# A change to a kernel

A Trainium2 kernel in raw Bass. Each change is traced through the code before it is run; then its result is given, and at the end why.

## The inputs

From the reference program:

~~~python
kernel_name = 'mk_seq_preln_d1_jaxref_r4_43890f'
_drawn_inputs = setup_inputs
def setup_inputs(seed: int=0):
    np.random.seed(seed)
    _w = jnp.asarray
    def _L0_attn_setup():
        import jax, jax.numpy as jnp
        import numpy as np
        HEADS = 32
        key = jax.random.key(seed)
        ks = jax.random.split(key, 5)
        H = 1024
        B, S = (2, 512)
        w_scale = 1.0 / np.sqrt(H)
        return {'x': jax.random.normal(ks[0], (B, S, H), dtype=jnp.float32), 'attn_qkvw': jax.random.normal(ks[1], (H, 3 * H), dtype=jnp.float32) * w_scale, 'attn_qkvb': jax.random.normal(ks[2], (3 * H,), dtype=jnp.float32) * 0.02, 'attn_ow': jax.random.normal(ks[3], (H, H), dtype=jnp.float32) * w_scale, 'attn_ob': jax.random.normal(ks[4], (H,), dtype=jnp.float32) * 0.02}
    _L0_attn_in = _L0_attn_setup()
    def _L0_ffn_setup():
        import jax, jax.numpy as jnp
        import numpy as np
        D = 1024
        F = 2752
        B, S = (4, 512)
        key = jax.random.key(seed)
        k_x, k_g, k_u, k_d = jax.random.split(key, 4)
        scale = 0.02
        return {'x': jax.random.normal(k_x, (B, S, D), dtype=jnp.float32), 'W_gate': jax.random.normal(k_g, (F, D), dtype=jnp.float32) * scale, 'W_up': jax.random.normal(k_u, (F, D), dtype=jnp.float32) * scale, 'W_down': jax.random.normal(k_d, (D, F), dtype=jnp.float32) * scale}
    _L0_ffn_in = _L0_ffn_setup()
    _d = {'L0_attn_x': _L0_attn_in['x'], 'L0_attn_attn_qkvw': _L0_attn_in['attn_qkvw'], 'L0_attn_attn_qkvb': _L0_attn_in['attn_qkvb'], 'L0_attn_attn_ow': _L0_attn_in['attn_ow'], 'L0_attn_attn_ob': _L0_attn_in['attn_ob'], 'L0_ffn_W_gate': _L0_ffn_in['W_gate'], 'L0_ffn_W_up': _L0_ffn_in['W_up'], 'L0_ffn_W_down': _L0_ffn_in['W_down']}
    _x0 = _d['L0_attn_x']
    _d['L0_attn_x'] = jax.random.normal(jax.random.fold_in(jax.random.key(seed), 1), (2, 1024, 1024), dtype=_x0.dtype)
    del _x0
    return _d
def setup_inputs(seed=0):
    import zlib
    import numpy as np
    out = dict(_drawn_inputs(seed))
    spreads = {}
    factors = {'L0_attn_attn_qkvb': 2.756, 'L0_attn_attn_ob': 2.815}
    for name, (base, spread) in spreads.items():
        noise = np.random.default_rng([zlib.crc32(name.encode()), seed]).standard_normal(out[name].shape)
        drawn = base * np.exp(spread * noise) if base else spread * noise
        out[name] = jnp.asarray(drawn.astype(out[name].dtype))
    for name, factor in factors.items():
        out[name] = (out[name] * factor).astype(out[name].dtype)
    return out
~~~

## The kernel

This version passes the check below. Parts that the changes do not touch are left out, as marked.

~~~python
import concourse.bass as bass
from concourse import mybir
from contextlib import ExitStack
B, S, H, HEADS, HD, F = 2, 1024, 1024, 32, 32, 2752
P = 128
KT = H // P
TT = S // P
NF = (F + P - 1) // P
FL = F - (NF - 1) * P
GH = 8
NG = HEADS // GH
ALL = B * HEADS
VW = 66
NPU = 5
LAG = 3
LEAD = 48
PACE = 3
AHEAD = 11
EPS = 1e-5
SCALE = HD ** -0.5
POOL_PL = (1, 4, 7, 10, 13)
NU = NF - 1
CH = NF // 2
DP = TT // 2 * B
AHEAD_G = 5
RING = 7
NW = 3 * NG
FIRST = [(0,), (1,), (2, 3), (4, 5), (6, 7)]
PARTS = [[(0, 0)], [(1, 1), (0, 1), (0, 0)], [(1, 1), (0, 1)], [(0, 1), (0, 0)], [(1, 1), (0, 1), (0, 0), (1, 0)], [(1, 0)], [(1, 1)]]
TAKEN = [0, 2, 4, 6, 8, 9, 10, 11, 11]
PLACE = [(0, 1, 2, 3, 4, 5, 6), (1, 2, 4, 0, 3, 6, 5)]
def schedule():
    steps, made, later, clock = [], {}, [], [0]
    def step(*s):
        steps.append(s)
        made[s] = clock[0]
    def defer(units, *s):
        later.append([units, s])
    follow = {}
    def due():
        clock[0] += 1
        for d in later:
            d[0] -= 1
        for d in [d for d in later if d[0] <= 0]:
            later.remove(d)
            step(*d[1])
            for units, s in follow.get(d[1][0], lambda *a: ())(*d[1][1:]):
                defer(units, *s)
    def until(*s):
        while s not in made:
            due()
# ... lines 52 to 68 left out
    def paired(n, i):
        for m in (2 * i, 2 * i + 1):
            for g in range(2):
                step("tr", n, m, g)
        step("e", n, i)
    def transposed(n, t):
        for g in range(2):
            step("tr", n, t, g)
            step("trh", n, t, g)
            step("trl", n, t, g)
    def norm(i):
        step("norm", i)
        for t in FIRST[i]:
            if t + 4 < TT:
                step("xload", t + 4)
    loads = [0]
    def loaded(i):
        while loads[0] <= min(i, B * NW - 1):
            n = loads[0]
            if n:
                until("wlo", n - 1, 3)
            step("wload", n)
            for q in range(4):
                defer(5 + (4 if n > 2 else 1) * q, "whi", n, q)
            loads[0] += 1
    groups = []
    def bank(rest=1):
        while len(groups) >= 2 and clock[0] < made.get(groups[-2], clock[0]) + rest:
            yield None
    def past(g):
        while g >= 2 and ("ctx", GH * (g - 1) - 1, TT - 1, 1) not in made:
            yield None
    def v_group(g):
        loaded(3 * g + 1)
        until("wlo", 3 * g, 3)
        yield from past(g)
        for t in range(TT):
            yield from v_tile(g, t)
        loaded(3 * g + 2)
    def v_tile(g, t):
        yield from bank()
        for k in range(KT):
            step("v", g, t, k)
            if k == KT - 1:
                groups.append(("vl", g, t))
                defer(2, "vh", g, t)
            yield 1.5
# ... lines 116 to 148 left out
    def turned(t):
        while ("nready", 1, t) not in made:
            yield None
        for g in range(2):
            yield from bank(2)
            step("tr", 1, t, g)
            groups.append(("trl", 1, t, g))
            defer(1, "trh", 1, t, g)
            yield 2
        if t + 5 < TT:
            defer(2, "nload", 1, t + 5)
    def second_batch():
        defer(5, "nload", 1, 4)
        yield from turned(2)
        loaded(NW + 1)
        yield from past(NG)
        for t in range(TT):
            yield from v_tile(NG, t)
            if t + 3 < TT:
                yield from turned(t + 3)
        loaded(NW + 2)
        yield from qk_chunk(KT, 0)
        yield from qk_chunk(KT, 1)
# ... lines 172 to 225 left out
    def background():
        for b in range(B):
            if b:
                yield from second_batch()
            for c in range(1, KT):
                if c % 2 == 0:
                    yield from v_group(NG * b + c // 2)
                yield from qk_chunk(KT * b + c, 0)
                yield from qk_chunk(KT * b + c, 1)
        yield from project(0)
    def run(steps_of):
        for _ in steps_of:
            due()
    def load_stack(j):
        if j < ALL:
            while ("qk", j // 4, 1, 1, KT - 1) not in made:
                more()
            for what in range(2):
                for half in range(2):
                    until("qkst", j // 4, what, half)
            step("stack", j)
    def scores(j, t, half):
        step("a", j, t, half)
        if t == TT - 1 and half == 1:
            step("mm", j)
            defer(2, "mrow", j)
# ... lines 252 to 281 left out
    def target(s):
        for (s0, w0), (s1, w1) in zip(marks, marks[1:]):
            if s <= s1:
                return w0 + (w1 - w0) * (s - s0) / (s1 - s0)
        return 1e9
    bg, spent = background(), 0
    def more():
        nonlocal spent
        w = next(bg)
        if w is None:
            due()
        else:
            spent += w
        return w
    def fill(s):
        nonlocal spent
        most = spent + 6
        while spent < min(target(s) + 4, most):
            w = next(bg, None)
            if w is None:
                break
            spent += w
# ... lines 304 to 314 left out
    def context(j, t, half):
        if t == 0 and half == 0:
            while ("v", j // GH, TT - 1, KT - 1) not in made:
                more()
            until("vl", j // GH, TT - 1)
        step("ctx", j, t, half)
        if t == TT - 1:
            step("u", j, half)
            if half == 1:
                defer(2, "ust", j)
                if j % 4 == 3:
                    sums.append(j // 4)
    def inverse(c):
        until("ust", 4 * c + 3)
        step("zin", c)
        defer(6 if c < B * KT - 1 else 4, "zinv", c)
# ... lines 331 to 378 left out
def products(u):
    return 3 if u % NF == NU else 7
def operands(u):
    return 2 if u % NF == NU else 7
def feed_forward(step):
# ... lines 384 to 386 left out
    follow = {}
    def then(u, q, *steps):
        follow.setdefault((u, q), []).extend(steps)
    for m in range(3, 7):
# ... lines 391 to 395 left out
        if i < 3:
            then(2 + 2 * i, 5, ("nload", 3, 2 * i + 2), ("nload", 3, 2 * i + 3))
    for m, at_, hi, lo in ((0, (NU - 1, 1), (NU - 1, 3), (NU - 1, 4)), (1, (NU - 1, 2), (NU - 1, 4), (NU - 1, 5)),
                           (2, (NU - 1, 4), (NU - 1, 6), (NU, 0)), (3, (NU, 0), (NU, 0), (NU, 0)), (4, (NU, 1), (NF, 0), (NF, 0)),
                           (5, (NU, 1), (NF, 1), (NF, 2)), (6, (NU, 2), (NF, 1), (NF, 1))):
        then(*at_, ("bload", 1, m))
        then(*hi, ("bhi", 1, m))
        then(*lo, ("blo", 1, m))
    late = B * NF
    for v in range(2):
        then(late - 5, 2 * v, ("hin", v))
        then(late - 4, 2 * v, ("hsp", v))
    for f, at_ in enumerate([(late - 2, 1)] * 4 + [(late - 2, 2)] * 4 + [(late - 2, 4)] * 3):
        then(*at_, ("tload", f))
    for f, at_ in enumerate([(late - 2, q) for q in (3, 3, 4, 4, 5, 5, 6, 6)] + [(late - 1, 0), (late - 1, 0), (late - 1, 1)]):
        then(*at_, ("tsp", f))
# ... lines 412 to 448 left out
    down(step)
def down(step):
    visits = 7 * DP
    step("hin", 2)
    for v in range(visits):
        q, j = divmod(v, DP)
        if v + 2 < visits:
            step("hsp", v + 2)
        if q < 6:
            for f in range(TAKEN[j], TAKEN[j + 1]):
                step("tload", CH * (q + 1) + f)
                if len(PARTS[q + 1]) > 1:
                    step("tadd", CH * (q + 1) + f)
            for f in range(TAKEN[j - 1], TAKEN[j]) if j else ():
                step("tsp", CH * (q + 1) + f)
        for block in {2: "x", 4: "zu", 5: "y"}.get(q, ""):
            step("yin", block, j)
            step("yadd", block, j)
        step("y", v)
        if q == 4 and j:
            step("out", "z", j - 1)
        if q == 5:
            step("out", *("yx"[0], j - 1) if j else ("z", DP - 1))
            if j > 1:
                step("out", "x", j - 2)
        if q == 6:
            step("out", *[("x", DP - 2), ("x", DP - 1)][j] if j < 2 else ("u", j - 2))
            if j == 0:
                step("out", "y", DP - 1)
        if v + 3 < visits:
            step("hin", v + 3)
    for j in range(DP - 2, DP):
        step("out", "u", j)
def of_v(g, t):
    return g * TT + t + 1
def of_qk(c, what, half):
    return (c * 2 + what) * 2 + half + 1
def of_tile(j, t, half):
    return (j * TT + t) * 2 + half + 1
def of_split(i):
    return 4 * (i + 1)
def of_part(c, half):
    return 2 * c + half + 1
def of_tr(n, t, g):
    return (n * TT + t) * 2 + g + 1
def of_norm(n, t):
    return n * TT + t + 1
def of_rstd(n, i=0):
    return i + 1 if n == 0 else len(FIRST) + n
def of_o(n, half):
    return 2 * n + half + 1
def of_product(u, q):
    return u // NF * (7 * NU + 3) + u % NF * 7 + q + 1
def of_operand(u, q):
    return u // NF * (7 * NU + 2) + u % NF * 7 + q + 1
def of_sum(u, n):
    return u // NF * (7 * NU + 2) + u % NF * 7 + n + 1
def of_weights(u, n):
    return u // NF * 4 * NU + u % NF * 4 + n + 1
def of_hidden(u, half):
    return 2 * u + (half if u % NF < NU else 1 - half) + 1
def of_block(b, m):
    return 2 * (7 * b + m + 1)
def of_block_of(b, q):
    return of_block(b, PLACE[b].index(q))
def of_down(q, j, n=0):
    return (0, 0, DP, 2 * DP, 4 * DP, 5 * DP, 6 * DP)[q] + (2 * j + n if q == 3 else j) + 1
def of_combined(m):
    q, f = divmod(m, CH)
    return sum(CH * (len(p) - 1) for p in PARTS[:q]) + (f + 1) * (len(PARTS[q]) - 1)
def of_y_part(block, j):
    return {"x": j, "z": DP + 2 * j, "u": DP + 2 * j + 1, "y": 3 * DP + j}[block] + 1
def of_pair(n, i):
    return 4 * (4 * (n - 2) + i + 1)
def on_pool(n):
    return n % 16 in POOL_PL and n // 16 < ALL - 1
def pool_lows(n):
    heads = min(n // 16, ALL - 1)
    return heads * len(POOL_PL) + (sum(m < n % 16 for m in POOL_PL) if heads < ALL - 1 else 0)
class Line:
    def __init__(self, engine, sems):
        self.engine, self.sems, self.passed = engine, sems, {}
    def wait_ge(self, name, n):
        if n > self.passed.get(name, 0):
            self.passed[name] = n
            self.engine.wait_ge(self.sems[name], n)
SEMS = ["d_const", "d_w", "g_wh", "v_wl", "p_tr", "a_xh", "v_xl", "v_st", "v_var", "a_sd", "v_rq", "v_n", "d_s", "v_ss",
# ... lines 536 to 542 left out
def program(nc, x, wqkv, bqkv, wo, bo, wgu, wt, wd, ident, out):
    f32, f32r = mybir.dt.float32, mybir.dt.float32r
    ALU, ACT, AX = mybir.AluOpType, mybir.ActivationFunctionType, mybir.AxisListType
    ctx = ExitStack()
    with ctx:
        s = {name: ctx.enter_context(nc.semaphore(name)) for name in SEMS}
        ps = [ctx.enter_context(nc.psum_tensor(f"ps{i}", [P, 512], f32)) for i in range(8)]
        def sb(name, shape, dt=f32):
            return ctx.enter_context(nc.sbuf_tensor(name, shape, dt))
        base = -(-nc.sbuf_base // 32) * 32
# ... lines 553 to 564 left out
        def at(name, kb, shape, dt=f32, start=None):
            return nc.alloc_sbuf_tensor_at(name, shape, dt, offset=(zone if start is None else start) + int(1024 * kb))
# ... lines 567 to 588 left out
        xr = [at(f"xr{i}", (145, 149, 44)[i], [P, H]) for i in range(3)]
        oraw = [at(f"oraw{i}", (32, 16)[i], [P, KT, 256]) for i in range(2)]
        bo_b = at("bo_b", 141, [P, H])
        eb = at("eb", 48, [P, 7, 4, P])
        bq = [(72, None), (88, None), (104, None)] + [(16 * i, base) for i in range(4)]
        bh = [at(f"bh{q}", kb, [P, 4, 512], f32r, start) for q, (kb, start) in enumerate(bq)]
        bl = [at(f"bl{q}", kb + 8, [P, 4, 512], f32r, start) for q, (kb, start) in enumerate(bq)]
        braw = [at(f"braw{q}", kb + 8, [P, 4, 512], f32, start) for q, (kb, start) in enumerate(bq)]
        whole = [at(f"whole{q}", kb, [P, 4, 512]) for q, kb in enumerate((80, 96, 112, 120, 128, 48, 56))]
# ... lines 598 to 606 left out
        tl = [at(f"tl{i}", kb + 2, [P, 512], f32r, start) for i, (kb, start) in enumerate(tq)]
        traw = [at(f"traw{i}", kb + 2, [P, 512], f32, start) for i, (kb, start) in enumerate(tq)]
        tt = [[at(f"tt{i}_{n}", kb, [P, 512], f32, start) for n, (kb, start) in enumerate(places)]
              for i, places in enumerate([[(56, base), (58, base), (60, base)], [(62, base), (128, None), (130, None)]])]
        sh = [at(f"sh{i}", (48, 59, 136)[i], [P, CH, P], f32r) for i in range(3)]
        sl_ = [at(f"sl{i}", (53.5, 64.5, 141.5)[i], [P, CH, P], f32r) for i in range(3)]
        sraw = [at(f"sraw{i}", (53.5, 64.5, 141.5)[i], [P, CH, P]) for i in range(3)]
        blocks = {n: [at(f"block_{n}{j}", kb + 2 * j, [P, 512]) for j in range(DP)] for n, kb in zip("xuyz", (72, 0, 16, 32))}
        yb = [at(f"yb{i}", (70, 132, 134, 153)[i], [P, 512]) for i in range(4)]
        def internal(name, shape):
            return nc.dram_tensor(name, shape, f32, kind="Internal").ap()
        q_d = internal("q_d", (2, B * H, S))
# ... lines 619 to 621 left out
        r_d = internal("r_d", (ALL, S))
        n_d = internal("n_d", (2, B * H, S))
        y_d = internal("y_d", (B, S, H))
        b_d = internal("b_d", (P, 7, 4, 512))
        a_d = internal("a_d", (B, 7, P, CH, S // 2))
        plan = schedule()
        def halves(half):
            return slice(512 * half, 512 * half + 512)
        def tile_of(t):
            return slice(P * t, P * t + P)
        def tile_at(m):
            return 4 * (m % 2) + m // 2
        def tr_bank(n, t, g):
            return ps[4 * (n - 2) + 2 * (t % 2) + g]
        def last_use(u, q):
            return of_product(u, q if u % NF < NU else q + 1)
        split_order = [(u, q) for u in range(B * NF) for q in range(operands(u))]
        def ring_free(n):
            return last_use(*split_order[n - RING]) if n >= RING else 0
        def bank_read(n):
            b, r = divmod(n, 7 * NU + 3)
            u, q = b * NF + min(r // 7, NU), r - 7 * min(r // 7, NU)
            if q == 0:
                return "a_x", u + 1
            return "v_po", of_sum(u, q - 1 if q < 3 or u % NF == NU else q)
        def gu_operand(u, q):
            raw, (s0, s1) = graw[u % 2], gs[u % 2]
            if u % NF == NU:
                return raw[:, 0, 4 * q:4 * q + 4, :]
            return (raw[:, 0, 0:4, :], s1[:, :, :], raw[:, 1, 0:4, :], s0[:, :, :], raw[:, 1, 4:8, :], raw[:, 0, 4:8, :], s1[:, :, :])[q]
        def block_raw(b, m):
            return (braw if b else whole)[PLACE[b][m]]
        def parts_of(n, i):
            return [eb[:, q, :, :] if n == 3 else whole[q][:, :, tile_of(i)] for q in range(7)]
        def block_free(b, q):
            return of_product(NF * b - 2, q) if q in (1, 2, 4) else of_product(NF * b - 1, {0: 0, 3: 1, 6: 1, 5: 2}[q])
        def slice_free(m):
            u = B * NF - 1
            return of_product(u - 1, (1, 1, 1, 1, 2, 2, 2, 2, 4, 4, 4)[m]) if m < CH else of_product(u, 2)
        def slice_loads(m):
            return sum(len(PARTS[q]) for q in range(m // CH % 2, m // CH + 1, 2))
        def slice_temps(m):
            return tt[(m - CH) % 2]
        def down_read(v):
            q, j = divmod(v, DP)
            return ("v_dp", of_down(q, j, 1)) if q else ("a_dx", j + 1)
        def pe_program(e):
            pe = Line(e, s)
            freed, groups = {}, 0
            a_free, scored = [("v_mx", 0), ("v_mx", 0)], 0
            def product3(dst, ah, al, bh, bl, k, last):
                e.matmul(dst, ah, bh, start=(k == 0), stop=False)
                e.matmul(dst, al, bh, start=False, stop=False)
                return e.matmul(dst, ah, bl, start=False, stop=last)
            for what, *at_ in plan:
                if what == "tr":
# ... lines 678 to 689 left out
                    else:
                        bk, src = tr_bank(n, t, g), turn[n][t]
                        if t >= 2:
                            pe.wait_ge("a_e", of_pair(n, t // 2 - 1))
                            pe.wait_ge("v_e", of_pair(n, t // 2 - 1))
                        elif n == 2:
                            pe.wait_ge("a_ph", of_tile(ALL - 1, TT - 1, 1))
# ... lines 697 to 774 left out
                elif what == "o":
                    n, half, k = at_
                    sl, z = n % 3, halves(half)
                    if k == 0:
                        nb = groups % 2
                        groups += 1
                        pe.wait_ge(f"d_ct{sl}", 32 * (n // 3 + 1))
                        pe.wait_ge("v_ol", 8 * (half + 1))
                        pe.wait_ge(*freed[nb])
# ... lines 784 to 787 left out
                elif what == "g":
# ... lines 789 to 791 left out
                    if n >= 4:
                        pe.wait_ge(*bank_read(n - 4))
                    else:
                        pe.wait_ge("a_e", of_pair(2, 3))
                        pe.wait_ge("v_e", of_pair(2, 3))
                    if u % NF < NU:
                        terms = [(q, q)]
                    else:
                        terms = [[(0, 0)], [(0, 3), (1, 6)], [(1, 5)]][q]
                    for i, (w, x_) in enumerate(terms):
                        r = of_operand(u, w)
                        pe.wait_ge("v_gl", r)
                        pe.wait_ge("v_bl", of_block_of(b, x_))
                        sl = (r - 1) % RING
                        for k in range(4):
                            m = product3(bk[:, :], gh[sl][:, k, :], gl[sl][:, k, :], bh[x_][:, k, :], bl[x_][:, k, :], 4 * i + k,
                                         4 * i + k == 4 * len(terms) - 1)
                    m.then_inc(s["p_g"], 1)
                elif what == "y":
                    v, = at_
                    q, j = divmod(v, DP)
                    bk = ps[v % 8]
                    if v >= 8:
                        pe.wait_ge(*down_read(v - 8))
                    elif v < 4:
                        for n in range(1, 5):
                            pe.wait_ge(*bank_read(of_product(B * NF - 1, 2) - n))
                    else:
                        pe.wait_ge("a_e", of_pair(3, 3))
                        pe.wait_ge("v_e", of_pair(3, 3))
                    pe.wait_ge("v_sl", v + 1)
                    for f in range(CH):
# ... lines 824 to 828 left out
        def act_program(e):
            act = Line(e, s)
            for what, *at_ in plan:
# ... lines 832 to 891 left out
                elif what == "ohi":
# ... lines 893 to 896 left out
                    act.wait_ge("p_v", of_v(B * NG - 1, TT - 1))
                    e.activation(xh[:, k, z], oraw[i % 2][:, k, :], ACT.Copy).then_inc(s["a_oh"], 1)
                elif what == "e":
                    n, i = at_
                    part = parts_of(n, i)
                    if n == 3:
                        act.wait_ge("v_bl", of_block(0, 6))
                        act.wait_ge("d_bs", 16 * i)
                    for q, m, g in ((0, 0, 0), (5, 0, 1), (2, 1, 0), (6, 1, 1)):
                        act.wait_ge("p_tr", of_tr(n, 2 * i + m, g))
                        src = tr_bank(n, m, g)[:, :].rearrange("p (k c) -> p k c", k=4)
                        e.activation(part[q], src, ACT.Copy).then_inc(s["a_e"], 1)
                elif what == "bhi":
                    b, m = at_
                    q = PLACE[b][m]
                    if b:
                        act.wait_ge(f"d_b{q}", 16)
                        act.wait_ge("p_g", block_free(b, q))
                    else:
                        act.wait_ge("v_e", of_pair(2, 3))
                        act.wait_ge("p_o", of_o(B * TT - 1, 1) if q >= 3 else 0)
                    for i in range(2):
                        z = slice(2 * i, 2 * i + 2)
                        e.activation(bh[q][:, z, :], block_raw(b, m)[:, z, :], ACT.Copy).then_inc(s["a_bh"], 1)
                elif what == "gsp":
                    u, q = at_
# ... lines 923 to 949 left out
                elif what == "hsp":
                    v, = at_
                    act.wait_ge(f"d_h{v % 3}", 16 * (v // 3 + 1))
                    e.activation(sh[v % 3][:, :, :], sraw[v % 3][:, :, :], ACT.Copy).then_inc(s["a_sh"], 1)
                elif what == "tsp":
                    m, = at_
                    a = m % (2 * CH)
                    act.wait_ge(f"d_t{a}", 16 * slice_loads(m))
                    if len(PARTS[m // CH]) > 1:
                        act.wait_ge("g_t", of_combined(m))
                    e.activation(th[a][:, :], traw[a][:, :], ACT.Copy).then_inc(s["a_th"], 1)
                elif what == "y":
                    v, = at_
                    if v < DP:
                        act.wait_ge("p_y", v + 1)
                        act.wait_ge("v_bl", of_block(1, 6))
                        e.activation(blocks["x"][v][:, :], ps[v % 8][:, :], ACT.Copy).then_inc(s["a_dx"], 1)
        def dve_program(e):
            dve = Line(e, s)
            stat = 0
            def reciprocal_root(n, z, i=0):
                nonlocal stat
                v, sd, r, u, q = *(rs[:, i, z] for i in range(4)), rq[:, n, z]
                e.tensor_scalar(v, mv[:, n, z, 1], EPS, None, ALU.add).then_inc(s["v_var"], 1)
                dve.wait_ge("a_sd", of_rstd(n, i))
                e.reciprocal(r, sd).then_inc(s["v_st"], 1)
# ... lines 976 to 984 left out
            for what, *at_ in plan:
# ... lines 986 to 1090 left out
                elif what == "cl":
# ... lines 1092 to 1095 left out
                    bias = bqkv_c[:, 2 * KT + c % KT:2 * KT + c % KT + 1]
                    e.scalar_tensor_tensor(cl[i][:, :], ca[i][:, :], bias, ch[i][:, :], ALU.add, ALU.subtract).then_inc(s["v_cl"], 1)
                elif what == "olo":
                    i, n = at_
                    k, z = slice(2 * n, 2 * n + 2), slice(256 * i, 256 * i + 256)
                    dve.wait_ge("a_oh", i * 4 + n + 1)
                    e.tensor_tensor(xl[:, k, z], oraw[i % 2][:, k, :], xh[:, k, z], ALU.subtract).then_inc(s["v_ol"], 1)
                elif what == "osum":
                    n, half = at_
                    z = halves(half)
                    dve.wait_ge("p_o", of_o(n, half))
                    dve.wait_ge("g_xr", n + 1)
                    e.tensor_tensor(xr[n % 3][:, z], ps[6 + bank_of["o", n, half]][:, :], xr[n % 3][:, z], ALU.add).then_inc(s["v_o"], 1)
                elif what == "e":
                    n, i = at_
                    first = of_pair(n, i) - 4
                    b12, b21, b22 = (tr_bank(n, m, g)[:, :].rearrange("p (k c) -> p k c", k=4) for m, g in ((1, 0), (0, 1), (1, 1)))
                    part = parts_of(n, i)
                    dve.wait_ge("d_bs", 16 * i if n == 3 else 0)
                    dve.wait_ge("p_tr", of_tr(n, 2 * i + 1, 1))
                    dve.wait_ge("a_e", first + 3)
                    e.tensor_tensor(part[3], b12, part[0], ALU.subtract).then_inc(s["v_e"], 1)
                    dve.wait_ge("a_e", first + 4)
                    e.tensor_tensor(part[2], b22, part[2], ALU.subtract).then_inc(s["v_e"], 1)
                    dve.wait_ge("v_e", first + 1)
                    e.tensor_tensor(part[1], b22, part[3], ALU.subtract).then_inc(s["v_e"], 1)
                    dve.wait_ge("v_e", first + 3)
                    e.scalar_tensor_tensor(part[4], b21, -1.0, part[1], ALU.mult, ALU.add).then_inc(s["v_e"], 1)
                elif what == "blo":
                    b, m = at_
                    q = PLACE[b][m]
                    for i in range(2):
                        z = slice(2 * i, 2 * i + 2)
                        dve.wait_ge("a_bh", of_block(b, m) - 1 + i)
                        e.tensor_tensor(bl[q][:, z, :], block_raw(b, m)[:, z, :], bh[q][:, z, :], ALU.subtract).then_inc(s["v_bl"], 1)
                elif what == "gsp":
                    u, q = at_
                    n = of_operand(u, q) - 1
                    dve.wait_ge("a_gh", n + 1)
                    e.tensor_tensor(gl[n % RING][:, :, :], gu_operand(u, q), gh[n % RING][:, :, :], ALU.subtract).then_inc(s["v_gl"], 1)
                elif what == "g":
                    u, q = at_
# ... lines 1138 to 1140 left out
                    bk = ps[(n - 1) % 4]
                    dve.wait_ge("p_g", n)
                    if u % NF == NU:
                        dve.wait_ge("a_x", u + 1)
# ... lines 1145 to 1185 left out
                elif what == "hsp":
                    v, = at_
                    dve.wait_ge("a_sh", v + 1)
                    e.tensor_tensor(sl_[v % 3][:, :, :], sraw[v % 3][:, :, :], sh[v % 3][:, :, :], ALU.subtract).then_inc(s["v_sl"], 1)
                elif what == "tsp":
                    m, = at_
                    a = m % (2 * CH)
                    dve.wait_ge("a_th", m + 1)
                    e.tensor_tensor(tl[a][:, :], traw[a][:, :], th[a][:, :], ALU.subtract).then_inc(s["v_tl"], 1)
                elif what == "y":
                    v, = at_
                    q, j = divmod(v, DP)
                    if q == 0:
                        continue
                    bk = ps[v % 8]
                    x_, u_, y_, z_ = (blocks[n][j] for n in "xuyz")
                    dve.wait_ge("p_y", v + 1)
                    if q == 1:
                        dve.wait_ge("a_dx", j + 1)
                        e.tensor_tensor(u_[:, :], bk[:, :], x_[:, :], ALU.add).then_inc(s["v_dp"], 1)
                    elif q == 2:
                        dve.wait_ge("v_dp", of_down(1, j))
# ... lines 1208 to 1214 left out
                    elif q == 5:
                        dve.wait_ge("g_y", of_y_part("x", j))
                        e.tensor_tensor(x_[:, :], bk[:, :], x_[:, :], ALU.add).then_inc(s["v_dp"], 1)
                    else:
                        dve.wait_ge("g_y", of_y_part("u", j))
# ... lines 1220 to 1299 left out
                        e.tensor_tensor(traw[a][:, :], traw[a][:, :], slice_temps(m)[n - 1][:, :], op).then_inc(s["g_t"], 1)
# ... lines 1301 to 1307 left out
        def sp_program(e):
            sp = Line(e, s)
            def copy(dst, src, name):
                dst, src = (a.bitcast(f32) if a.dtype == f32r else a for a in (dst, src))
                e.dma_start(dst, src).then_inc(s[name], 16)
            for what, *at_ in plan:
# ... lines 1314 to 1457 left out
                    copy(y_d[b, tile_of(t), :], xr[n % 3][:, :], f"d_ys{n % 3}")
                elif what == "bst":
                    n, i = at_
                    sp.wait_ge("a_e", of_pair(n, i))
                    sp.wait_ge("v_e", of_pair(n, i))
                    copy(b_d[:, :, :, tile_of(i)], eb[:, :, :, :], "d_bs")
                elif what == "bload":
                    b, m = at_
                    sp.wait_ge("d_bs", 16 * 4)
                    q = PLACE[b][m]
                    sp.wait_ge("p_g", block_free(b, q))
                    copy(braw[q][:, :, :], b_d[:, q, :, :], f"d_b{q}")
                elif what == "gin":
                    u, = at_
                    if u >= 2:
                        sp.wait_ge("v_gl", of_operand(u - 2, operands(u - 2) - 1))
# ... lines 1474 to 1492 left out
                elif what == "hin":
                    v, = at_
                    q, j = divmod(v, DP)
                    b, i = divmod(j, TT // 2)
                    sp.wait_ge(f"d_a{q}", 16 * CH * (b + 1))
                    if v >= 3:
                        sp.wait_ge("p_y", v - 2)
                    elif v == 2:
                        for a in range(7):
                            sp.wait_ge(f"d_a{a}", 16 * CH * B)
                        sp.wait_ge("p_g", of_product(B * NF - 1, 2))
                    copy(sraw[v % 3][:, :, :], a_d[b, q, :, :, tile_of(i)], f"d_h{v % 3}")
                elif what == "tload":
                    m, = at_
                    q, f = divmod(m, CH)
                    a = m % (2 * CH)
                    if q >= 2:
                        sp.wait_ge("p_y", DP * (q - 1))
                    else:
                        sp.wait_ge("p_g", slice_free(m))
                    if len(PARTS[q]) > 1 and m >= CH + 2:
                        sp.wait_ge("g_t", of_combined(m - 2))
                    for n, (fh, nh) in enumerate(PARTS[q]):
                        to = slice_temps(m)[n - 1] if n else traw[a]
                        copy(to[:, :], wd[tile_of(f + CH * fh), halves(nh)], f"d_t{a}")
# ... lines 1518 to 1523 left out
                elif what == "out":
# ... lines 1525 to 1530 left out
                    copy(out[b, tile_of(i + t), halves(nh)], blocks[block][j][:, :], "d_out")
            sp.wait_ge("d_out", 16 * 4 * DP)
        bank_of = {}
        taken = {"bg": 0, "a": 0}
        for step in plan:
# ... lines 1536 to 1551 left out
def kernel(L0_attn_x, L0_attn_attn_qkvw, L0_attn_attn_qkvb, L0_attn_attn_ow, L0_attn_attn_ob,
# ... lines 1553 to 1559 left out
    def rows_first(w):
        return c(w.reshape(-1, P, KT, P).transpose(0, 3, 2, 1))
# ... lines 1562 to 1573 left out
    args = [nc.dram_tensor(f"in_{n}", a.shape, mybir.dt.from_np(a.dtype), kind="ExternalInput").ap() for n, a in arrays.items()]
    args.append(nc.dram_tensor("out_0", (B, S, H), mybir.dt.float32, kind="ExternalOutput").ap())
# ... lines 1576 to 1579 left out
~~~

## The check

Each version is built for the chip and then run in the instruction-level simulator with its race detector on. The run must end, and the outputs must be finite and agree with the reference within bounds. A version can fail by a data race, a semaphore race, a deadlock, NaN or inf, wrong values, a read of memory that it has not written, or a refusal by the build. The simulator fills memory that was never written with NaN and refuses most reads of bytes that still belong to an earlier tile.

## Change 1, to the kernel above

~~~diff
--- before.py
+++ after.py
@@ -27,8 +27,9 @@
 NW = 3 * NG
 FIRST = [(0,), (1,), (2, 3), (4, 5), (6, 7)]
 PARTS = [[(0, 0)], [(1, 1), (0, 1), (0, 0)], [(1, 1), (0, 1)], [(0, 1), (0, 0)], [(1, 1), (0, 1), (0, 0), (1, 0)], [(1, 0)], [(1, 1)]]
-TAKEN = [0, 2, 4, 6, 8, 9, 10, 11, 11]
-PLACE = [(0, 1, 2, 3, 4, 5, 6), (1, 2, 4, 0, 3, 6, 5)]
+TAKEN = [0, 2, 4, 6, 8, 10, 11, 11, 11]
+PLACE = [(0, 1, 2, 3, 4, 5, 6), (1, 2, 4)]
+WHOLE = (0, 3, 5, 6)
 def schedule():
     steps, made, later, clock = [], {}, [], [0]
     def step(*s):
@@ -396,15 +397,18 @@
         if i < 3:
             then(2 + 2 * i, 5, ("nload", 3, 2 * i + 2), ("nload", 3, 2 * i + 3))
     for m, at_, hi, lo in ((0, (NU - 1, 1), (NU - 1, 3), (NU - 1, 4)), (1, (NU - 1, 2), (NU - 1, 4), (NU - 1, 5)),
-                           (2, (NU - 1, 4), (NU - 1, 6), (NU, 0)), (3, (NU, 0), (NU, 0), (NU, 0)), (4, (NU, 1), (NF, 0), (NF, 0)),
-                           (5, (NU, 1), (NF, 1), (NF, 2)), (6, (NU, 2), (NF, 1), (NF, 1))):
-        then(*at_, ("bload", 1, m))
+                           (2, (NU - 1, 4), (NU - 1, 6), (NU, 0))):
+        then(*at_, ("bload", PLACE[1][m]))
         then(*hi, ("bhi", 1, m))
         then(*lo, ("blo", 1, m))
+    for q, at_ in ((0, (NU, 0)), (3, (NU, 1)), (5, (NU, 2)), (6, (NU, 2))):
+        then(*at_, ("bload", q))
     late = B * NF
     for v in range(2):
         then(late - 5, 2 * v, ("hin", v))
         then(late - 4, 2 * v, ("hsp", v))
+    then(late - 1, 0, ("hin", 2))
+    then(late - 1, 2, ("hsp", 2))
     for f, at_ in enumerate([(late - 2, 1)] * 4 + [(late - 2, 2)] * 4 + [(late - 2, 4)] * 3):
         then(*at_, ("tload", f))
     for f, at_ in enumerate([(late - 2, q) for q in (3, 3, 4, 4, 5, 5, 6, 6)] + [(late - 1, 0), (late - 1, 0), (late - 1, 1)]):
@@ -449,17 +453,16 @@
     down(step)
 def down(step):
     visits = 7 * DP
-    step("hin", 2)
     for v in range(visits):
         q, j = divmod(v, DP)
-        if v + 2 < visits:
+        if 2 < v + 2 < visits:
             step("hsp", v + 2)
         if q < 6:
             for f in range(TAKEN[j], TAKEN[j + 1]):
                 step("tload", CH * (q + 1) + f)
                 if len(PARTS[q + 1]) > 1:
                     step("tadd", CH * (q + 1) + f)
-            for f in range(TAKEN[j - 1], TAKEN[j]) if j else ():
+            for f in range(TAKEN[j - 2], TAKEN[j - 1]) if j > 1 else ():
                 step("tsp", CH * (q + 1) + f)
         for block in {2: "x", 4: "zu", 5: "y"}.get(q, ""):
             step("yin", block, j)
@@ -518,8 +521,10 @@
     return sum(CH * (len(p) - 1) for p in PARTS[:q]) + (f + 1) * (len(PARTS[q]) - 1)
 def of_y_part(block, j):
     return {"x": j, "z": DP + 2 * j, "u": DP + 2 * j + 1, "y": 3 * DP + j}[block] + 1
+def of_pair_hi(n, i):
+    return 4 * (i + 1) if n == 2 else 16 + 6 * (i + 1)
 def of_pair(n, i):
-    return 4 * (4 * (n - 2) + i + 1)
+    return 4 * (i + 1) if n == 2 else 16 + 8 * (i + 1)
 def on_pool(n):
     return n % 16 in POOL_PL and n // 16 < ALL - 1
 def pool_lows(n):
@@ -589,7 +594,9 @@
         xr = [at(f"xr{i}", (145, 149, 44)[i], [P, H]) for i in range(3)]
         oraw = [at(f"oraw{i}", (32, 16)[i], [P, KT, 256]) for i in range(2)]
         bo_b = at("bo_b", 141, [P, H])
-        eb = at("eb", 48, [P, 7, 4, P])
+        eb = [at(f"eb{q}", 48 + 2 * q, [P, 4, P]) for q in range(7)]
+        eh = [at(f"eh{i}", kb, [P, 4, P], f32r) for i, kb in enumerate((62, 128, 130, 132))]
+        el = [at(f"el{i}", 48 + 2 * q, [P, 4, P], f32r) for i, q in enumerate(WHOLE)]
         bq = [(72, None), (88, None), (104, None)] + [(16 * i, base) for i in range(4)]
         bh = [at(f"bh{q}", kb, [P, 4, 512], f32r, start) for q, (kb, start) in enumerate(bq)]
         bl = [at(f"bl{q}", kb + 8, [P, 4, 512], f32r, start) for q, (kb, start) in enumerate(bq)]
@@ -607,12 +614,13 @@
         tl = [at(f"tl{i}", kb + 2, [P, 512], f32r, start) for i, (kb, start) in enumerate(tq)]
         traw = [at(f"traw{i}", kb + 2, [P, 512], f32, start) for i, (kb, start) in enumerate(tq)]
         tt = [[at(f"tt{i}_{n}", kb, [P, 512], f32, start) for n, (kb, start) in enumerate(places)]
-              for i, places in enumerate([[(56, base), (58, base), (60, base)], [(62, base), (128, None), (130, None)]])]
-        sh = [at(f"sh{i}", (48, 59, 136)[i], [P, CH, P], f32r) for i in range(3)]
-        sl_ = [at(f"sl{i}", (53.5, 64.5, 141.5)[i], [P, CH, P], f32r) for i in range(3)]
-        sraw = [at(f"sraw{i}", (53.5, 64.5, 141.5)[i], [P, CH, P]) for i in range(3)]
-        blocks = {n: [at(f"block_{n}{j}", kb + 2 * j, [P, 512]) for j in range(DP)] for n, kb in zip("xuyz", (72, 0, 16, 32))}
-        yb = [at(f"yb{i}", (70, 132, 134, 153)[i], [P, 512]) for i in range(4)]
+              for i, places in enumerate([[(56, base), (58, base), (60, base)], [(62, base), (142, None), (144, None)],
+                                                                                                [(120, None), (122, None), (124, None)]])]
+        sh = [at(f"sh{i}", (48, 59, 128)[i], [P, CH, P], f32r) for i in range(3)]
+        sl_ = [at(f"sl{i}", (53.5, 64.5, 82.5)[i], [P, CH, P], f32r) for i in range(3)]
+        sraw = [at(f"sraw{i}", (53.5, 64.5, 82.5)[i], [P, CH, P]) for i in range(3)]
+        blocks = {n: [at(f"block_{n}{j}", kb + 2 * j + (54 if n == "x" and j > 4 else 0), [P, 512]) for j in range(DP)] for n, kb in zip("xuyz", (72, 0, 16, 32))}
+        yb = [at(f"yb{i}", (70, 146, 148, 153)[i], [P, 512]) for i in range(4)]
         def internal(name, shape):
             return nc.dram_tensor(name, shape, f32, kind="Internal").ap()
         q_d = internal("q_d", (2, B * H, S))
@@ -622,7 +630,7 @@
         r_d = internal("r_d", (ALL, S))
         n_d = internal("n_d", (2, B * H, S))
         y_d = internal("y_d", (B, S, H))
-        b_d = internal("b_d", (P, 7, 4, 512))
+        b_d = internal("b_d", (P, 11, 4, 512))
         a_d = internal("a_d", (B, 7, P, CH, S // 2))
         plan = schedule()
         def halves(half):
@@ -652,7 +660,7 @@
         def block_raw(b, m):
             return (braw if b else whole)[PLACE[b][m]]
         def parts_of(n, i):
-            return [eb[:, q, :, :] if n == 3 else whole[q][:, :, tile_of(i)] for q in range(7)]
+            return [eb[q][:, :, :] if n == 3 else whole[q][:, :, tile_of(i)] for q in range(7)]
         def block_free(b, q):
             return of_product(NF * b - 2, q) if q in (1, 2, 4) else of_product(NF * b - 1, {0: 0, 3: 1, 6: 1, 5: 2}[q])
         def slice_free(m):
@@ -661,7 +669,7 @@
         def slice_loads(m):
             return sum(len(PARTS[q]) for q in range(m // CH % 2, m // CH + 1, 2))
         def slice_temps(m):
-            return tt[(m - CH) % 2]
+            return tt[(m - CH) % 3]
         def down_read(v):
             q, j = divmod(v, DP)
             return ("v_dp", of_down(q, j, 1)) if q else ("a_dx", j + 1)
@@ -690,7 +698,7 @@
                     else:
                         bk, src = tr_bank(n, t, g), turn[n][t]
                         if t >= 2:
-                            pe.wait_ge("a_e", of_pair(n, t // 2 - 1))
+                            pe.wait_ge("a_e", of_pair_hi(n, t // 2 - 1))
                             pe.wait_ge("v_e", of_pair(n, t // 2 - 1))
                         elif n == 2:
                             pe.wait_ge("a_ph", of_tile(ALL - 1, TT - 1, 1))
@@ -792,7 +800,7 @@
                     if n >= 4:
                         pe.wait_ge(*bank_read(n - 4))
                     else:
-                        pe.wait_ge("a_e", of_pair(2, 3))
+                        pe.wait_ge("a_e", of_pair_hi(2, 3))
                         pe.wait_ge("v_e", of_pair(2, 3))
                     if u % NF < NU:
                         terms = [(q, q)]
@@ -801,7 +809,10 @@
                     for i, (w, x_) in enumerate(terms):
                         r = of_operand(u, w)
                         pe.wait_ge("v_gl", r)
-                        pe.wait_ge("v_bl", of_block_of(b, x_))
+                        if b and x_ in WHOLE:
+                            pe.wait_ge(f"d_b{x_}", 32)
+                        else:
+                            pe.wait_ge("v_bl", of_block_of(b, x_))
                         sl = (r - 1) % RING
                         for k in range(4):
                             m = product3(bk[:, :], gh[sl][:, k, :], gl[sl][:, k, :], bh[x_][:, k, :], bl[x_][:, k, :], 4 * i + k,
@@ -810,14 +821,14 @@
                 elif what == "y":
                     v, = at_
                     q, j = divmod(v, DP)
-                    bk = ps[v % 8]
+                    bk = ps[(v + 4) % 8]
                     if v >= 8:
                         pe.wait_ge(*down_read(v - 8))
-                    elif v < 4:
+                    elif v >= 4:
                         for n in range(1, 5):
                             pe.wait_ge(*bank_read(of_product(B * NF - 1, 2) - n))
                     else:
-                        pe.wait_ge("a_e", of_pair(3, 3))
+                        pe.wait_ge("a_e", of_pair_hi(3, 3))
                         pe.wait_ge("v_e", of_pair(3, 3))
                     pe.wait_ge("v_sl", v + 1)
                     for f in range(CH):
@@ -901,11 +912,17 @@
                     part = parts_of(n, i)
                     if n == 3:
                         act.wait_ge("v_bl", of_block(0, 6))
-                        act.wait_ge("d_bs", 16 * i)
-                    for q, m, g in ((0, 0, 0), (5, 0, 1), (2, 1, 0), (6, 1, 1)):
+                        act.wait_ge("d_bs", 176 * i)
+                    moves = ((0, 0, 0), (5, 0, 1), (2, 1, 0), (6, 1, 1))
+                    for q, m, g in moves:
                         act.wait_ge("p_tr", of_tr(n, 2 * i + m, g))
                         src = tr_bank(n, m, g)[:, :].rearrange("p (k c) -> p k c", k=4)
-                        e.activation(part[q], src, ACT.Copy).then_inc(s["a_e"], 1)
+                        to = eh[WHOLE.index(q)][:, :, :] if n == 3 and q in (5, 6) else part[q]
+                        e.activation(to, src, ACT.Copy).then_inc(s["a_e"], 1)
+                    if n == 3:
+                        for k, q in enumerate((0, 3)):
+                            act.wait_ge("v_e", of_pair(n, i) - 7)
+                            e.activation(eh[k][:, :, :], part[q], ACT.Copy).then_inc(s["a_e"], 1)
                 elif what == "bhi":
                     b, m = at_
                     q = PLACE[b][m]
@@ -962,8 +979,8 @@
                     v, = at_
                     if v < DP:
                         act.wait_ge("p_y", v + 1)
-                        act.wait_ge("v_bl", of_block(1, 6))
-                        e.activation(blocks["x"][v][:, :], ps[v % 8][:, :], ACT.Copy).then_inc(s["a_dx"], 1)
+                        act.wait_ge("v_bl", of_block(1, 2))
+                        e.activation(blocks["x"][v][:, :], ps[(v + 4) % 8][:, :], ACT.Copy).then_inc(s["a_dx"], 1)
         def dve_program(e):
             dve = Line(e, s)
             stat = 0
@@ -1108,19 +1125,25 @@
                     e.tensor_tensor(xr[n % 3][:, z], ps[6 + bank_of["o", n, half]][:, :], xr[n % 3][:, z], ALU.add).then_inc(s["v_o"], 1)
                 elif what == "e":
                     n, i = at_
-                    first = of_pair(n, i) - 4
+                    first, copied = of_pair(n, i - 1) if i else 16 * (n - 2), of_pair_hi(n, i - 1) if i else 16 * (n - 2)
+                    part = parts_of(n, i)
                     b12, b21, b22 = (tr_bank(n, m, g)[:, :].rearrange("p (k c) -> p k c", k=4) for m, g in ((1, 0), (0, 1), (1, 1)))
-                    part = parts_of(n, i)
-                    dve.wait_ge("d_bs", 16 * i if n == 3 else 0)
+                    dve.wait_ge("d_bs", 176 * i if n == 3 else 0)
                     dve.wait_ge("p_tr", of_tr(n, 2 * i + 1, 1))
-                    dve.wait_ge("a_e", first + 3)
+                    dve.wait_ge("a_e", copied + 3)
                     e.tensor_tensor(part[3], b12, part[0], ALU.subtract).then_inc(s["v_e"], 1)
-                    dve.wait_ge("a_e", first + 4)
+                    dve.wait_ge("a_e", copied + 4)
                     e.tensor_tensor(part[2], b22, part[2], ALU.subtract).then_inc(s["v_e"], 1)
                     dve.wait_ge("v_e", first + 1)
                     e.tensor_tensor(part[1], b22, part[3], ALU.subtract).then_inc(s["v_e"], 1)
                     dve.wait_ge("v_e", first + 3)
                     e.scalar_tensor_tensor(part[4], b21, -1.0, part[1], ALU.mult, ALU.add).then_inc(s["v_e"], 1)
+                    if n == 3:
+                        e.tensor_tensor(el[2][:, :, :], b21, eh[2][:, :, :], ALU.subtract).then_inc(s["v_e"], 1)
+                        e.tensor_tensor(el[3][:, :, :], b22, eh[3][:, :, :], ALU.subtract).then_inc(s["v_e"], 1)
+                        for k, q in enumerate((0, 3)):
+                            dve.wait_ge("a_e", copied + 5 + k)
+                            e.tensor_tensor(el[k][:, :, :], part[q], eh[k][:, :, :], ALU.subtract).then_inc(s["v_e"], 1)
                 elif what == "blo":
                     b, m = at_
                     q = PLACE[b][m]
@@ -1197,7 +1220,7 @@
                     q, j = divmod(v, DP)
                     if q == 0:
                         continue
-                    bk = ps[v % 8]
+                    bk = ps[(v + 4) % 8]
                     x_, u_, y_, z_ = (blocks[n][j] for n in "xuyz")
                     dve.wait_ge("p_y", v + 1)
                     if q == 1:
@@ -1458,15 +1481,20 @@
                     copy(y_d[b, tile_of(t), :], xr[n % 3][:, :], f"d_ys{n % 3}")
                 elif what == "bst":
                     n, i = at_
-                    sp.wait_ge("a_e", of_pair(n, i))
+                    sp.wait_ge("a_e", of_pair_hi(n, i))
                     sp.wait_ge("v_e", of_pair(n, i))
-                    copy(b_d[:, :, :, tile_of(i)], eb[:, :, :, :], "d_bs")
+                    for q in PLACE[1]:
+                        copy(b_d[:, q, :, tile_of(i)], eb[q][:, :, :], "d_bs")
+                    for k, q in enumerate(WHOLE):
+                        copy(b_d[:, q, :, tile_of(i)], el[k][:, :, :], "d_bs")
+                        copy(b_d[:, 7 + k, :, tile_of(i)], eh[k][:, :, :], "d_bs")
                 elif what == "bload":
-                    b, m = at_
-                    sp.wait_ge("d_bs", 16 * 4)
-                    q = PLACE[b][m]
-                    sp.wait_ge("p_g", block_free(b, q))
-                    copy(braw[q][:, :, :], b_d[:, q, :, :], f"d_b{q}")
+                    q, = at_
+                    sp.wait_ge("d_bs", 176 * 4)
+                    sp.wait_ge("p_g", block_free(1, q))
+                    copy((bl if q in WHOLE else braw)[q][:, :, :], b_d[:, q, :, :], f"d_b{q}")
+                    if q in WHOLE:
+                        copy(bh[q][:, :, :], b_d[:, 7 + WHOLE.index(q), :, :], f"d_b{q}")
                 elif what == "gin":
                     u, = at_
                     if u >= 2:
@@ -1498,9 +1526,9 @@
                     if v >= 3:
                         sp.wait_ge("p_y", v - 2)
                     elif v == 2:
-                        for a in range(7):
-                            sp.wait_ge(f"d_a{a}", 16 * CH * B)
-                        sp.wait_ge("p_g", of_product(B * NF - 1, 2))
+                        sp.wait_ge("p_g", of_product(B * NF - 1, 0))
+                    else:
+                        sp.wait_ge("d_bs", 176 * 4)
                     copy(sraw[v % 3][:, :, :], a_d[b, q, :, :, tile_of(i)], f"d_h{v % 3}")
                 elif what == "tload":
                     m, = at_
@@ -1510,8 +1538,10 @@
                         sp.wait_ge("p_y", DP * (q - 1))
                     else:
                         sp.wait_ge("p_g", slice_free(m))
-                    if len(PARTS[q]) > 1 and m >= CH + 2:
-                        sp.wait_ge("g_t", of_combined(m - 2))
+                    if len(PARTS[q]) > 1:
+                        sp.wait_ge("g_t", of_combined(m - 3))
+                        for i in (3, 2, 1, 6, 4, 5, 0):
+                            sp.wait_ge(f"d_a{i}", 16 * CH * B)
                     for n, (fh, nh) in enumerate(PARTS[q]):
                         to = slice_temps(m)[n - 1] if n else traw[a]
                         copy(to[:, :], wd[tile_of(f + CH * fh), halves(nh)], f"d_t{a}")
~~~

### Trace

1. The diff in order:
   - `TAKEN` and `PLACE[1]` are shortened and `WHOLE` is added.
   - `bload` now carries only `q`. Blocks 0, 3, 5 and 6 of batch 1 get no `bhi`/`blo`.
   - `hin 2`/`hsp 2` move from `down` to unit late-1. `tsp` lags one more visit.
   - `of_pair_hi` is added, and `of_pair` counts 8 per pair for n=3.
   - `eb` is split into seven tiles; `eh` and `el` are added.
   - A third `tt` set is added. `tt1`, `sh2`/`sl2`/`sraw2`, x blocks 5-7 and `yb1`/`yb2` move.
   - `b_d` has 11 planes.
   - `slice_temps` is modulo 3. The y banks shift by 4.
   - Waits on `a_e`, `v_e`, `d_bs`, `d_b*`, `v_bl`, `d_a*` and `g_t` change.

2. `a_e` and `v_e` totals. For n=2 there are 4 + 4 per pair, ending at 16 each. For n=3 ACT makes 4 moves and 2 copies: 22, 28, 34, 40, which is `16 + 6 * (i + 1)`. DVE makes 4, then `el[2]`, `el[3]`, `el[0]`, `el[1]`: 24, 32, 40, 48, which is `16 + 8 * (i + 1)`. The bases `first`/`copied` at i=0 are 16 and 16; at i=3 they are 40 and 34. All agree.

3. Does ACT read `part[0]` and `part[3]` safely? It waits `v_e >= of_pair(n, i) - 7`, which is first+1, the increment of the `part[3]` write. DVE reached that write after `a_e >= copied + 3`, so ACT's own write of `part[0]` (copied+1) is complete as well. The same-engine read-after-write is therefore closed by a semaphore round trip.

4. DVE's in-place lows. `el[0]` lies at 48, the bytes of `eb[0]`; `el[1]` at 54, `eb[3]`; `el[2]` and `el[3]` at 58 and 60, which no n=3 part now writes as `eb`. `el[k] = part[q] - eh[k]` waits `copied + 5 + k`, so ACT has finished reading that part. DVE's earlier readers of `part[0]` and `part[3]` are ops first+1 and first+3, and `dve.wait_ge("v_e", first + 3)` precedes. `el[2]` uses b21 = bank (m 0, g 1), the source of q=5; `el[3]` uses b22, the source of q=6. `copied + 4` was already waited, so values are visible and ACT is off those banks. PSUM supplies only one of the two inputs in each op, as the Trainium skill's PSUM page requires.

5. Reuse across pairs. `bst` issues 3 + 8 = 11 DMAs, 176 in all. ACT and DVE wait `176 * i` before rewriting, a full total. No DMA of pair i+1 can be issued earlier, since `bst` waits that pair's `a_e` and `v_e`. Partial increments thus cannot satisfy the wait falsely (the DMA page's warning on shared semaphores).

6. Where does `eh` lie? 62-64 is in `whole6` (56-64); 128-134 is in `whole4` (128-136). ACT waits `v_bl` for block (0, 6), value 14, so every batch-0 split has read `whole`. Other buffers near 128 are declared in omitted lines and cannot be checked.

7. Contents of `b_d`. Planes 1, 2, 4 hold raw parts; 0, 3, 5, 6 hold lows; 7-10 hold highs in `WHOLE` order. `bload` waits 704 = 176 * 4, then fills `bl[q]` from plane q and `bh[q]` from `7 + WHOLE.index(q)`. The halves are not swapped. `copy` bitcasts both f32r ends to f32, so no cast is asked of an SP queue.

8. Is the overwritten block free? For q 0, 3, 6, 5 `block_free(1, q)` is product 0, 1, 1, 2 of unit NF-1. The terms there use x_ = 0; then 3 and 6; then 5. Both `bh` and `bl` are dead by then. The two loads give `d_b{q}` 32, exactly the PE wait; raw blocks give 16, the `bhi` wait. Batch-1 `v_bl` becomes 16, 18, 20 for m = 0..2, matching `of_block(1, m)`, and the ACT y wait is now `of_block(1, 2)` = 20, which is reachable. SP waits only on products placed earlier, so no cycle is seen.

9. `hin 2` early. `sraw2` at 82.5-88 lies in `bl0` (80-88). The last use of block 0 is product 0 of unit late-1, the value SP now waits for. `sh2` at 128-133.5 overlays `eh` 1-3; SP has passed `d_bs` 704 at `hin 0`, and ACT follows `d_h2`, so order is transitive. The `d_a0` threshold for v=2 is the batch-0 one already passed by v=0. `hin 4` needs batch 1 and waits `16 * CH * 2`.

10. Handover in `down`. `hsp` at v=0 is skipped by `2 < v + 2`; v=1 gives `hsp 3`, and `hin 3` is issued at the end of v=0. Every number occurs once, in order. The follow key (late-1, 2) has a product, since `products` gives 3; the dispatch itself is omitted.

11. `TAKEN` has nine entries. Loads per j are 2, 2, 2, 2, 2, 1, 0, 0: eleven. `tsp` at j=2 takes 0-1, and at j=7 takes `TAKEN[5]..TAKEN[6]` = 10. All eleven slices are split before the next q.

12. Does the temporary ring hold? m=11, 14 share set 0; `of_combined(11)` = 2 for m=14 is slice 11 finished. m=22 uses set 2, last used by m=19, and waits `of_combined(19)`. m=44 uses set 0, last used by 41, and waits 42 = 33 + 9. The first wait, `of_combined(8)`, is 0. PARTS[4] needs three temporaries and each set has three. Each awaited `tadd` is earlier in the plan.

13. Removed `d_a` waits. The old `hin 2` guarded everything later on SP. Now `tload` of q=1, at v=0, waits all seven at 352 before `tt` is written. `hin 3` follows it on SP, so x3 onward on ACT is ordered behind it through `d_h`. x0-x2 at 72-78 overlay only `bh0` among printed buffers, and PE has finished all products before y.

14. Late layout: `sh0`/`sl0` 48-59, `sh1`/`sl1` 59-70, `yb0` 70-72, x0-4 72-82, `sraw2` 82.5-88, `tt2` 120-126, `sh2` 128-133.5, x5-7 136-142, `tt1` 142-146 (plus base 62), `yb1`/`yb2` 146-150. None overlap. The list `tq` is omitted; slots released by `slice_free` after products 1, 2 and 4 would suit 88-120 and base 16-32, but that is not proved. `xr` at 145-153 belongs to the finished projection.

15. PSUM. Visits 0-3 now use ps4-7, last used by n=3 transposes; PE waits `a_e` 40 and `v_e` 48. Visits 4-7 use ps0-3 after `bank_read` of the last four products. Visit v+8 returns to the bank of v and waits `down_read(v)`. ACT and DVE use the same shifted index. DVE's still-running reads of ps0-3 therefore never share a bank with visits 0-3.

16. Weighing. No printed line gives a fault. The riskiest new access is `sraw2`/`sh2` written while the last unit still runs; `sp.wait_ge("p_g", of_product(B * NF - 1, 0))` closes the 82.5-88 half and the earlier `d_bs` wait closes the overlap with `eh`. What remains open is an omitted buffer at 120-150. The forecast is that the version passes.

Verdict before the run: it passes the check (chance of passing: 80 in 100).

### Result

The version passed the check.

## Why change 1 passed

A near version read memory that it had not written, or went out of bounds:

~~~text
RuntimeError: Attempt to read data for sbuf tensor eb_133 (id: 102) accessed memory that's potentially conflicting with
  - el0_138 (line 571, 
~~~

From that version to this one (the hunks that bear on the fault; 3 others are left out):

~~~diff
--- before.py
+++ after.py
@@ -595,5 +595,5 @@
         oraw = [at(f"oraw{i}", (32, 16)[i], [P, KT, 256]) for i in range(2)]
         bo_b = at("bo_b", 141, [P, H])
-        eb = at("eb", 48, [P, 7, 4, P])
+        eb = [at(f"eb{q}", 48 + 2 * q, [P, 4, P]) for q in range(7)]
         eh = [at(f"eh{i}", kb, [P, 4, P], f32r) for i, kb in enumerate((62, 128, 130, 132))]
         el = [at(f"el{i}", 48 + 2 * q, [P, 4, P], f32r) for i, q in enumerate(WHOLE)]
@@ -661,5 +661,5 @@
             return (braw if b else whole)[PLACE[b][m]]
         def parts_of(n, i):
-            return [eb[:, q, :, :] if n == 3 else whole[q][:, :, tile_of(i)] for q in range(7)]
+            return [eb[q][:, :, :] if n == 3 else whole[q][:, :, tile_of(i)] for q in range(7)]
         def block_free(b, q):
             return of_product(NF * b - 2, q) if q in (1, 2, 4) else of_product(NF * b - 1, {0: 0, 3: 1, 6: 1, 5: 2}[q])
@@ -1484,12 +1484,14 @@
                     sp.wait_ge("a_e", of_pair_hi(n, i))
                     sp.wait_ge("v_e", of_pair(n, i))
-                    copy(b_d[:, 0:7, :, tile_of(i)], eb[:, :, :, :], "d_bs")
-                    for k in range(4):
+                    for q in PLACE[1]:
+                        copy(b_d[:, q, :, tile_of(i)], eb[q][:, :, :], "d_bs")
+                    for k, q in enumerate(WHOLE):
+                        copy(b_d[:, q, :, tile_of(i)], el[k][:, :, :], "d_bs")
                         copy(b_d[:, 7 + k, :, tile_of(i)], eh[k][:, :, :], "d_bs")
                 elif what == "bload":
                     q, = at_
-                    sp.wait_ge("d_bs", 80 * 4)
+                    sp.wait_ge("d_bs", 176 * 4)
                     sp.wait_ge("p_g", block_free(1, q))
-                    copy(braw[q][:, :, :], b_d[:, q, :, :], f"d_b{q}")
+                    copy((bl if q in WHOLE else braw)[q][:, :, :], b_d[:, q, :, :], f"d_b{q}")
                     if q in WHOLE:
                         copy(bh[q][:, :, :], b_d[:, 7 + WHOLE.index(q), :, :], f"d_b{q}")
~~~

The easiest place to break is the aliasing of `el` over `eb`. `el` is allocated at `48 + 2 * q` for q in (0, 3, 5, 6), that is 48, 54, 58 and 60, the same bytes as those four parts of `eb`.

In the near version `eb` was one tensor, `[P, 7, 4, P]`, and the store `copy(b_d[:, 0:7, :, tile_of(i)], eb[:, :, :, :], "d_bs")` read all seven parts under that name after DVE had written the lows under the names `el`. The message names just this: a read of `eb_133` meets `el0_138`. The checker's rule, from the message and the stated check, is that most reads through the old name of bytes last written through another tensor are refused, this store's among them.

This version stores only `for q in PLACE[1]` (1, 2, 4) from `eb[q]`, at 50, 52 and 56, and stores the lows by `el[k][:, :, :]`. No store reads an aliased part through `eb`. Before the lows are written, `part[0]` and `part[3]` are read as `eb[0]` and `eb[3]`, while those names still own the bytes; parts 5 and 6 go straight to `eh`.

The counts follow: 3 + 8 = 11 DMAs per pair, 176, against 1 + 4 = 5, 80, before.

The trace in hindsight. The forecast was right. Step 4 decided it for the aliased bytes, with step 5's total of 11 * 16 = 176; step 7 matched the planes of `b_d` with `bl` and `bh`. Step 4 did not say that the store must use the name `el`, the rule the near run shows; step 7 only checked which planes hold lows.

Recounted: 16 + 6 * 4 = 40, 16 + 8 * 4 = 48, 704 = 176 * 4, `of_block(1, 2)` = 20, `of_combined(41)` = 33 + 9 = 42, the value that slice 44 waits for. One statement is false: step 1 says that `TAKEN` is shortened, but it has nine entries before and after, and only its values change (`PLACE[1]` alone is shortened); step 11 counts the nine entries correctly, so the forecast does not rest on it.

Steps 6, 10 and 14 rested partly on left-out buffers and dispatch; step 14 called the `tq` places unproved. The simulator's pass settles those doubts for its own run only; nothing on a chip is shown (not run).

To carry over. When a change writes a result in place through a second tensor name over the same bytes, check that every later read, DMA stores included, uses the new name, and that the completion totals match the new number of DMAs.
